# A change to a kernel

A Trainium2 kernel in Tile for eight cores. Each change is traced through the code before it is run; then its result is given, and at the end why.

## The inputs

From the reference program:

~~~python
kernel_name = 'mk_cond_resid_d2_seqx_r4_6ac598'
_drawn_inputs = setup_float32
def setup_float32(seed: int=0):
    np.random.seed(seed)
    _w = jnp.asarray
    def _rec_inputs():
        import jax
        import jax.numpy as jnp
        _rk = jax.random.key(0)
        x = 7.22e-05 + 1 * jax.random.normal(jax.random.fold_in(_rk, 1), (16, 256, 512), jnp.float32)
        _lenS = 256 - jax.random.randint(jax.random.fold_in(_rk, 7), (16,), 0, max(1, 256 // 4) + 1, jnp.int32)
        _lenS2 = 256 - jax.random.randint(jax.random.fold_in(_rk, 8), (16,), 0, max(1, 256 // 4) + 1, jnp.int32)
        cond_2048 = jax.random.bernoulli(jax.random.fold_in(_rk, 11), 0.5063, (16, 512)).astype(jnp.float32)
        return (x, cond_2048)
    x, cond_2048 = _rec_inputs()
    def _L0_cond_setup():
        import jax, jax.numpy as jnp
        import numpy as np
        NH = 8
        NEG = -1e+30
        key = jax.random.key(0)
        k1, k2, k3, k4 = jax.random.split(key, 4)
        B, D, T = (4, 256, 512)
        x = jax.random.normal(k1, (B, D, T), dtype=jnp.float32)
        mask = jax.random.randint(k2, (B, T), 0, 2).astype(jnp.float32)
        lim = float(np.sqrt(6.0 / (D + D)))
        Wq = jax.random.uniform(k3, (D, D), dtype=jnp.float32, minval=-lim, maxval=lim)
        Wo = jax.random.uniform(k4, (D, D), dtype=jnp.float32, minval=-lim, maxval=lim)
        return {'x': x, 'mask': mask, 'Wq': Wq, 'Wo': Wo}
    _L0_cond_all = _L0_cond_setup()
    _L0_cond_in = {k: v for k, v in _L0_cond_all.items() if k in ('Wq', 'Wo')}
    del _L0_cond_all
    def _L1_cond_setup():
        import jax, jax.numpy as jnp
        import numpy as np
        B, T, D = (16, 128, 512)
        key = jax.random.key(0)
        k0, k1, k2, k3 = jax.random.split(key, 4)
        scale = 1.0 / np.sqrt(D)
        return {'initial_state': jax.random.normal(k0, (B, D), jnp.float32), 'inputs': jax.random.normal(k1, (B, T, D), jnp.float32), 'W_ih': jax.random.normal(k2, (D, 3 * D), jnp.float32) * scale, 'W_hh': jax.random.normal(k3, (D, 3 * D), jnp.float32) * scale, 'b_ih': jnp.zeros((3 * D,), jnp.float32), 'b_hh': jnp.zeros((3 * D,), jnp.float32)}
    _L1_cond_all = _L1_cond_setup()
    _L1_cond_in = {k: v for k, v in _L1_cond_all.items() if k in ('W_ih', 'W_hh', 'b_ih', 'b_hh')}
    del _L1_cond_all
    return {'x': x, 'cond_2048': cond_2048, 'L0_cond_Wq': _L0_cond_in['Wq'], 'L0_cond_Wo': _L0_cond_in['Wo'], 'L1_cond_W_ih': _L1_cond_in['W_ih'], 'L1_cond_W_hh': _L1_cond_in['W_hh'], 'L1_cond_b_ih': _L1_cond_in['b_ih'], 'L1_cond_b_hh': _L1_cond_in['b_hh']}
def setup_float32(seed=0):
    import zlib
    import numpy as np
    out = dict(_drawn_inputs(seed))
    spreads = {'L1_cond_b_ih': (0.0, 0.1), 'L1_cond_b_hh': (0.0, 0.1)}
    factors = {}
    for name, (base, spread) in spreads.items():
        noise = np.random.default_rng([zlib.crc32(name.encode()), seed]).standard_normal(out[name].shape)
        drawn = base * np.exp(spread * noise) if base else spread * noise
        out[name] = jnp.asarray(drawn.astype(out[name].dtype))
    for name, factor in factors.items():
        out[name] = (out[name] * factor).astype(out[name].dtype)
    return out
def setup_inputs():
    return {k: jnp.asarray(v).astype(jnp.bfloat16) for k, v in setup_float32(0).items()}
~~~

## The kernel

This version passes the check below.

~~~python
import concourse.bass as bass
from concourse import mybir
BF = mybir.dt.bfloat16
F32 = mybir.dt.float32
I32 = mybir.dt.int32
AF = mybir.ActivationFunctionType
OP = mybir.AluOpType
AX = mybir.AxisListType
ET = mybir.EngineType
PSUM = bass.MemoryType.PSUM
L = 16
C = 16
N = 2 * C
J = 320
MID = J // 2
OFF = -500.0
SCALE = 32.0 ** -0.5
NEG = -1e30 / SCALE
SAFE = 1e26
TOL = 2.0 ** -5
GROUP = [list(range(8))]
GATES = {"r": 0, "z": 1, "n": 2}
ORDER = ("raa naa rba rab nab rbb nba nbb zaa zab ra rb zba zbb "
         "X Pra 1a 2a 1b 2b Pna ca ta Pza Prb Pnb ha cb "
         "tb 3a hb 4a 3b Pzb 4b")
PIECES = ((0, 4), (4, 4), (8, 2), (10, 2), (12, 2), (14, 2))
def input_shard_spec():
    ax = ("core_a", "core_b", "hbm")
    return {"x": (ax, None, None), "cond_2048": (ax, None)}
class K:
    pass
def kernel(tc, ins, outs):
    nc = tc.nc
    s = K()
    s.tc, s.nc, s.out = tc, nc, outs[0]
    x, cond = ins["x"], ins["cond_2048"]
    Wq, Wo = ins["L0_cond_Wq"], ins["L0_cond_Wo"]
    Wih, Whh = ins["L1_cond_W_ih"], ins["L1_cond_W_hh"]
    bih, bhh = ins["L1_cond_b_ih"], ins["L1_cond_b_hh"]
    with tc.tile_pool(name="const", bufs=1) as cp, tc.tile_pool(name="gw", bufs=3) as s.gw, \
            tc.tile_pool(name="pp", bufs=1, space=PSUM) as s.pp:
        s.cp = cp
        s.xn = cp.tile([128, 2, 2, 512], BF, name="xn")
        s.wqn = cp.tile([128, 2, 256], BF, name="wqn")
        s.won = cp.tile([128, 2, 256], BF, name="won")
        s.maskb = cp.tile([128, 2, 512], BF, name="maskb")
        s.condr = cp.tile([2, 512], BF, name="condr")
        s.wih = cp.tile([128, 4, 1536], BF, name="wih")
        s.whh = cp.tile([128, 4, 1536], BF, name="whh")
        s.brow = cp.tile([2, 1536], BF, name="brow")
        s.ident = cp.tile([128, 128], BF, name="ident")
        s.tri = cp.tile([128, 128], BF, name="tri")
        s.ones = cp.tile([128, 512], BF, name="ones")
        s.onesc = cp.tile([128, 1], F32, name="onesc")
        s.flag = cp.tile([1, 4], I32, name="flag")
        s.warm = cp.tile([1, 2], F32, name="warm")
        nc.sync.dma_start(out=s.wqn[:], in_=Wq[:, :].rearrange("(k p) d -> p k d", p=128))
        nc.scalar.dma_start(out=s.xn[:, 0], in_=x[0].rearrange("(k p) t -> p k t", p=128))
        nc.sync.dma_start(out=s.condr[:], in_=cond[:, :])
        nc.sync.dma_start(out=s.maskb[:], in_=cond[:, :].unsqueeze(0).broadcast_to([128, 2, 512]))
        nc.sync.dma_start(out=s.xn[:, 1], in_=x[1].rearrange("(k p) t -> p k t", p=128))
        nc.sync.dma_start(out=s.won[:], in_=Wo[:, :].rearrange("(k p) d -> p k d", p=128))
        nc.sync.dma_start(out=s.brow[0:1, :], in_=bih[:].unsqueeze(0))
        nc.sync.dma_start(out=s.brow[1:2, :], in_=bhh[:].unsqueeze(0))
        nc.sync.dma_start(out=s.wih[:], in_=Wih[:, :].rearrange("(k p) d -> p k d", p=128))
        nc.sync.dma_start(out=s.whh[:], in_=Whh[:, :].rearrange("(k p) d -> p k d", p=128))
        nc.vector.memset(s.ones[:], 1.0)
        nc.vector.memset(s.warm[:], 0.0)
        nc.scalar.activation(s.warm[:, 1:2], s.warm[:, 0:1], AF.Exp)
        nc.gpsimd.memset(s.ident[:], 0.0)
        nc.gpsimd.affine_select(out=s.ident[:], in_=s.ident[:], compare_op=OP.not_equal, fill=1.0, base=0,
                                pattern=[[-1, 128]], channel_multiplier=1)
        nc.gpsimd.affine_select(out=s.tri[:], in_=s.ones[:, 0:128], compare_op=OP.is_ge, fill=0.0, base=0,
                                pattern=[[1, 128]], channel_multiplier=-1)
        s.x1T = cp.tile([128, 4, L, 2, C], BF, name="x1T")
        s.xc = s.x1T[:].rearrange("p k l b c -> p k (l b c)")
        s.gi0 = [cp.tile([128, 4, 4, N], BF, name=f"gi0{a}") for a in range(3)]
        s.gi = cp.tile([128, L - 4, 12, N], BF, name="gi")
        s.wqT = cp.tile([128, 2, 256], BF, name="wqT")
        s.woT = cp.tile([128, 2, 256], BF, name="woT")
        s.V = cp.tile([128, 2, 4, 256], BF, name="V")
        s.bias = cp.tile([128, 12], F32, name="bias")
        s.bhn = cp.tile([128, 4, N], BF, name="bhn")
        s.mcol = cp.tile([128, 4, 2], BF, name="mcol")
        s.need = cp.tile([128, 1], F32, name="need")
        s.H = [cp.tile([128, 2, L, N], BF, name=f"H{i}") for i in range(2)]
        s.E = [[cp.tile([128, 2, 2, C + 1], BF, name=f"E{j}{i}") for i in range(2)] for j in range(3)]
        with tc.tile_pool(name="at", bufs=1) as s.ap, tc.tile_pool(name="aw", bufs=3) as s.aw, \
                tc.tile_pool(name="aps", bufs=6, space=PSUM) as s.sp:
            with tc.manual_schedule(engines={ET.PE, ET.DVE, ET.Activation}):
                attention(s)
        with tc.tile_pool(name="gt", bufs=1) as s.gp, tc.tile_pool(name="gps", bufs=1, space=PSUM) as s.gq:
            gru(s)
def total(s, v, dst):
    ps = s.gq.tile([1, 1], F32, name="psf", tag="pz0")
    s.nc.tensor.matmul(ps[:], v, s.onesc[:], start=True, stop=True)
    s.nc.vector.tensor_copy(dst, ps[:])
def load_flag(s, col):
    return s.nc.values_load(s.flag[0:1, col:col + 1], min_val=0, max_val=1024)
def project(s, ps, l0, l1, ms, bs=(0, 2)):
    o = ps.rearrange("p m (l b c) -> p m l b c", b=2, c=C)[:, :, :, bs[0]:bs[1], :]
    for j, m in enumerate(ms):
        for k in range(4):
            s.nc.tensor.matmul(o[:, j], s.wih[:, k, m * 128:(m + 1) * 128], s.x1T[:, k, l0:l1, bs[0]:bs[1], :],
                               start=k == 0, stop=k == 3)
def gates_of(s, l0, l1, m0, m1):
    a = m0 // 4
    return s.gi0[a][:, l0:l1, m0 - 4 * a:m1 - 4 * a, :] if l0 < 4 else s.gi[:, l0 - 4:l1 - 4, m0:m1, :]
def place(s, eng, ps, l0, l1, ms):
    n = len(ms)
    if eng == "act":
        for j, m in enumerate(ms):
            s.nc.scalar.activation(gates_of(s, l0, l1, m, m + 1)[:, :, 0, :], ps[:, j, :].rearrange("p (l n) -> p l n", n=N),
                                   AF.Identity, bias=s.bias[:, m:m + 1])
    else:
        s.nc.vector.tensor_tensor(gates_of(s, l0, l1, ms[0], ms[0] + n).rearrange("p l m n -> p m l n"),
                                  ps.rearrange("p m (l n) -> p m l n", n=N),
                                  s.bias[:, ms[0]:ms[0] + n].unsqueeze(2).unsqueeze(3).broadcast_to([128, n, l1 - l0, N]),
                                  op=OP.add)
def out_proj(s, ps, ctxT, b, h, part):
    nc = s.nc
    for i in range(2):
        t = slice((2 * h + i) * 128, (2 * h + i + 1) * 128)
        if part != 1:
            for dk in range(2):
                nc.tensor.matmul(ps[:, i, dk * 128:(dk + 1) * 128], s.xn[:, b, dk, t], s.ident[:],
                                 start=i == 0 and dk == 0, stop=False)
            nc.tensor.matmul(ps[:, i, :], ctxT[:, 0, t], s.woT[:, 0, :], start=False, stop=False)
        if part != 0:
            nc.tensor.matmul(ps[:, i, :], ctxT[:, 1, t], s.woT[:, 1, :], start=False, stop=i == 1)
def put_x1T(s, ps, b, h, engs):
    for i in range(2):
        f = s.nc.scalar.copy if engs[i] == "act" else s.nc.vector.tensor_copy
        f(s.x1T[:, 2 * h + i, :, b, :], ps[:, i, :].rearrange("p (c l) -> p l c", l=L))
def attention(s):
    tc, nc, ap, aw, pp, sp, V = s.tc, s.nc, s.ap, s.aw, s.pp, s.sp, s.V
    vec, act, pool, pe = nc.vector, nc.scalar, nc.gpsimd, nc.tensor
    big = lambda: sp.tile([128, 512], F32, name="s1")
    bank = lambda tag="mm": pp.tile([128, 512], F32, name="pu", tag=tag)
    copy = {"act": act.copy, "dve": vec.tensor_copy}
    jrow = ap.tile([128, 384], BF, name="jrow")
    jcol = ap.tile([128, 4], F32, name="jcol")
    mean = ap.tile([128, 1], BF, name="mean")
    Sel = ap.tile([128, 2, 4, 384], BF, name="Sel")
    SelT = [ap.tile([128, 3, 512], BF, name=f"SelT{b}") for b in range(2)]
    qc = [ap.tile([128, 2, 384], BF, name=f"qc{b}") for b in range(2)]
    Vc = [ap.tile([128, 2, 8, 33], BF, name=f"Vc{b}") for b in range(2)]
    V3 = [ap.tile([128, 4, 2, 33], BF, name=f"V3{b}") for b in range(2)]
    ctx = [ap.tile([128, 3, 256], BF, name=f"ctx{b}") for b in range(2)]
    vm = [ap.tile([128, 2], F32, name=f"vm{b}") for b in range(2)]
    off = [ap.tile([128, 512], BF, name=f"off{b}") for b in range(2)]
    ctxT = [ap.tile([128, 2, 512], BF, name=f"ctxT{b}") for b in range(2)]
    rcs = ap.tile([128, 2, 4, 3, 2, 1], F32, name="rcs")
    pool.iota(jrow[:, 0:J], pattern=[[1, J]], base=-MID, channel_multiplier=0, allow_small_or_imprecise_dtypes=True)
    pool.iota(jrow[:, J:384], pattern=[[1, 384 - J]], base=256 - MID, channel_multiplier=0, allow_small_or_imprecise_dtypes=True)
    pool.iota(jcol[:, 0:2], pattern=[[128, 2]], base=1, channel_multiplier=1, allow_small_or_imprecise_dtypes=True)
    for h in range(2):
        r = slice(64 * h, 64 * h + 64)
        pool.iota(jcol[r, 3:4], pattern=[[0, 1]], base=257, channel_multiplier=1, allow_small_or_imprecise_dtypes=True)
    pool.iota(jcol[:, 2:3], pattern=[[0, 1]], base=J - 127, channel_multiplier=1, allow_small_or_imprecise_dtypes=True)
    pool.memset(jcol[0:64, 2:3], -1000.0)
    pool.memset(mean[:], 1.0 / 512)
    pool.memset(s.onesc[:], 1.0)
    for b in range(2):
        pool.memset(V3[b][:], 0.0)
        pool.memset(ctx[b][0:64, 2, :], 0.0)
    wp = big()
    def warm(n, f=512):
        for _ in range(n):
            pe.matmul(wp[:, 0:f], s.ones[:, 0:128], s.ones[:, 0:f], start=True, stop=True)
    def select(b):
        for k in range(4):
            vec.tensor_scalar(Sel[:, b, k, :], jrow[:], rcol[:, k, b:b + 1], None, op0=OP.is_equal)
    def turn(src, dst, eng):
        pt = sp.tile([128, 2, 256], BF, name="pt", tag="s1")
        for dk in range(2):
            for ek in range(2):
                pe.transpose(pt[:, dk, ek * 128:(ek + 1) * 128], src[:, ek, dk * 128:(dk + 1) * 128], s.ident[:])
        copy[eng](dst[:], pt[:])
    def values(b, engs):
        for i in range(2):
            ps = big()
            for t in range(2):
                tb = 2 * i + t
                for dk in range(2):
                    pe.matmul(ps[:, 256 * t:256 * t + 256], s.xn[:, b, dk, tb * 128:(tb + 1) * 128], s.wqT[:, dk, :],
                              start=dk == 0, stop=dk == 1)
            copy[engs[i]](V[:, b, 2 * i:2 * i + 2, :], ps[:].rearrange("p (t e) -> p t e", t=2))
    def pack_q(b, e, eng):
        ps = big()
        for k in range(4):
            pe.matmul(ps[:, 0:384], V[:, b, k, 128 * e:128 * e + 128], Sel[:, b, k, :], start=k == 0, stop=k == 3)
        copy[eng](qc[b][:, e, :], ps[:, 0:384])
    def pack_v(b, eng):
        pt = sp.tile([128, 3, 256], BF, name="ptv", tag="s1")
        for jt in range(3):
            for e in range(2):
                pe.transpose(pt[:, jt, e * 128:(e + 1) * 128], qc[b][:, e, jt * 128:(jt + 1) * 128], s.ident[:])
        copy[eng](Vc[b][:, :, :, 0:32], pt[:, 0:2].rearrange("p t (h d) -> p t h d", h=8))
        v = pt[:, 2].rearrange("p (g q d) -> p g q d", q=2, d=32)
        for q in range(2):
            copy[eng](V3[b][64 * q:64 * q + 64, :, q, 0:32], v[64 * q:64 * q + 64, :, q, :])
    def mean_v(b):
        ps = big()
        for e in range(2):
            for k in range(4):
                pe.matmul(ps[:, e:e + 1], V[:, b, k, 128 * e:128 * e + 128], mean[:], start=k == 0, stop=k == 3)
        vec.tensor_copy(vm[b][:], ps[:, 0:2])
    def start():
        mc = s.mcol[:].rearrange("p (i k) b -> p i k b", i=2)
        for i in range(2):
            pool.memset(s.E[0][i][:], 0.0)
            for j in range(3):
                pool.tensor_copy(s.E[j][i][:, :, :, 0], mc[:, i])
    R = {}
    def ranks(b):
        r = R[b] = aw.tile([128, 512], F32, name="r")
        vec.tensor_tensor_scan(r[:], s.ones[:], s.maskb[:, b], 0.0, op0=OP.mult, op1=OP.add)
    def count(b):
        last = R[b][:, 511:512]
        for t in range(2):
            vec.tensor_tensor(Vc[b][:, t, :, 32:33], jcol[:, t:t + 1].unsqueeze(2).broadcast_to([128, 8, 1]),
                              last.unsqueeze(2).broadcast_to([128, 8, 1]), op=OP.is_le)
        for q in range(2):
            h = slice(64 * q, 64 * q + 64)
            vec.tensor_tensor(V3[b][h, :, q, 32:33], jcol[h, 3:4].unsqueeze(2).broadcast_to([64, 4, 1]),
                              last[h].unsqueeze(2).broadcast_to([64, 4, 1]), op=OP.is_le)
    def spread(b):
        pool.tensor_scalar(off[b][:], s.maskb[:, b], -1.0, 1.0, op0=OP.mult, op1=OP.add)
        r2 = aw.tile([128, 512], F32, name="r2")
        pool.tensor_tensor(r2[:], R[b][:], s.maskb[:, b], op=OP.mult)
        for jt in range(3):
            pool.tensor_scalar(SelT[b][:, jt, :], r2[:], jcol[:, jt:jt + 1], None, op0=OP.is_equal)
    P = {}
    def score(*us):
        todo = []
        for b, e, u in us:
            p = P[b, e, u] = aw.tile([128, 2, J], BF, name="P", bufs=10)
            for i in range(2):
                ps = big()
                todo.append((p[:, i, :], ps))
                if u == 0:
                    for q in range(2):
                        j = 32 * (2 * i + q)
                        pe.matmul(ps[64 * q:64 * q + 64, 0:J], qc[b][j:j + 32, e, 256:J], qc[b][j:j + 32, e, 0:J],
                                  start=True, stop=True, tile_position=(j, 64 * q))
                else:
                    j, kt = 64 * ((u - 1) // 2) + 32 * i, (u - 1) % 2
                    pe.matmul(ps[:, 0:J], qc[b][j:j + 32, e, kt * 128:(kt + 1) * 128], qc[b][j:j + 32, e, 0:J],
                              start=True, stop=True, tile_position=(j, 0))
        for p, ps in todo:
            act.activation(p, ps[:, 0:J], AF.Exp, scale=SCALE)
    starts = (0, 128, J - 128)
    def weigh(b, e, i):
        pc = pp.tile([128, 3, 2, 33], F32, name="pc", tag="mm" if i else "pc")
        g = 2 * e + i
        for t, o in enumerate(starts):
            pe.matmul(pc[:, t], P[b, e, 0][:, i, o:o + 128], V3[b][:, g], start=True, stop=False)
            for kt in range(2):
                for q in range(2):
                    pe.matmul(pc[:, t, q, :], P[b, e, 1 + 2 * i + kt][:, q, o:o + 128], Vc[b][:, kt, 2 * g + q, :],
                              start=False, stop=kt == 1 and q == 1)
        rc = rcs[:, b, g]
        vec.reciprocal(rc, pc[:, :, :, 32:33])
        o = ctx[b][:, :, 64 * g:64 * g + 64].rearrange("p t (q d) -> p t q d", q=2)
        for p, t in ((slice(0, 128), slice(0, 2)), (slice(64, 128), slice(2, 3))):
            n, m = p.stop - p.start, t.stop - t.start
            vec.tensor_tensor(o[p, t], pc[p, t, :, 0:32], rc[p, t].broadcast_to([n, m, 2, 32]), op=OP.mult)
    def unpack(b, e):
        o = big()
        for jt in range(3):
            pe.matmul(o[:], ctx[b][:, jt, e * 128:(e + 1) * 128], SelT[b][:, jt, :], start=jt == 0, stop=jt == 2)
        for c in (slice(0, 256), slice(256, 512)) if e else (slice(0, 512),):
            vec.scalar_tensor_tensor(ctxT[b][:, e, c], off[b][:, c], vm[b][:, e:e + 1], o[:, c], op0=OP.mult, op1=OP.add)
    def project_out(b, h, engs):
        o = big()[:].rearrange("p (i d) -> p i d", i=2)
        out_proj(s, o, ctxT[b], b, h, 2)
        put_x1T(s, o, b, h, engs)
    def small():
        ps = big()[:, 0:24].rearrange("p (m o) -> p m o", o=2)
        for m in range(12):
            pe.matmul(ps[:, m, :], s.brow[:, m * 128:(m + 1) * 128], s.ones[0:2, 0:2] if m < 8 else s.ident[0:2, 0:2],
                      start=True, stop=True)
        vec.tensor_copy(s.bias[:], ps[:, :, 0])
        vec.tensor_copy(s.bhn[:], ps[:, 8:12, 1:2].broadcast_to([128, 4, N]))
    warm(6)
    turn(s.wqn, s.wqT, "act")
    ps = pp.tile([128, 2, 4, 2], F32, name="psm", tag="pc")
    for k in range(4):
        pe.matmul(ps[:, 0, k, :], s.condr[:, k * 128:(k + 1) * 128], s.ident[0:2, 0:2], start=True, stop=True)
    vec.tensor_copy(s.mcol[:], ps[:, 0])
    rcol = ap.tile([128, 4, 2], F32, name="rcol")
    wcol = ap.tile([128, 4, 2], F32, name="wcol")
    vec.tensor_scalar(wcol[:], s.mcol[:], -2 * OFF, OFF, op0=OP.mult, op1=OP.add)
    warm(1, 256)
    for k in range(4):
        pe.matmul(ps[:, 1, k, :], s.tri[:], s.mcol[:, k, :], start=True, stop=k == 0)
        for i in range(k):
            pe.matmul(ps[:, 1, k, :], s.ones[:, 0:128], s.mcol[:, i, :], start=False, stop=i == k - 1)
    vec.scalar_tensor_tensor(rcol[:], ps[:, 1], -1.0 - MID, wcol[:], op0=OP.add, op1=OP.min)
    cmax = ap.tile([128, 4], F32, name="cmax")
    select(0)
    values(0, ("act", "dve"))
    values(1, ("act", "act"))
    select(1)
    pack_q(0, 0, "act")
    pack_q(0, 1, "act")
    ranks(0)
    score((0, 0, 0), (0, 0, 1))
    pack_v(0, "dve")
    count(0)
    spread(0)
    mean_v(0)
    pack_q(1, 0, "dve")
    score((0, 0, 2), (0, 0, 3))
    pack_q(1, 1, "dve")
    ranks(1)
    weigh(0, 0, 0)
    score((0, 0, 4), (0, 1, 0))
    pack_v(1, "dve")
    mean_v(1)
    count(1)
    spread(1)
    start()
    score((0, 1, 1), (0, 1, 2))
    weigh(0, 0, 1)
    turn(s.won, s.woT, "dve")
    score((0, 1, 3), (0, 1, 4))
    weigh(0, 1, 0)
    unpack(0, 0)
    score((1, 0, 0), (1, 0, 1))
    small()
    weigh(0, 1, 1)
    score((1, 0, 2), (1, 0, 3))
    unpack(0, 1)
    weigh(1, 0, 0)
    score((1, 0, 4), (1, 1, 0))
    project_out(0, 0, ("dve", "dve"))
    score((1, 1, 1), (1, 1, 2))
    weigh(1, 0, 1)
    project_out(0, 1, ("dve", "dve"))
    score((1, 1, 3), (1, 1, 4))
    act.activation(s.warm[:, 1:2], P[1, 1, 4][0:1, 1, 0:1], AF.Sigmoid)
    weigh(1, 1, 0)
    unpack(1, 0)
    gates = [(f().rearrange("p (m n) -> p m n", m=4), range(a, a + 4))
             for f, a in ((lambda: big()[:], 0), (lambda: big()[:], 4), (lambda: bank("pc")[:], 8))]
    for p, ms in gates[0:1]:
        project(s, p, 0, 4, ms, (0, 1))
    weigh(1, 1, 1)
    vec.tensor_reduce(cmax[:, 0:1], rcol[:], axis=AX.XY, op=OP.max)
    for p, ms in gates[1:3]:
        project(s, p, 0, 4, ms, (0, 1))
    unpack(1, 1)
    Z = [f()[:].rearrange("p (i d) -> p i d", i=2) for f in (bank, big)]
    for h in range(2):
        out_proj(s, Z[h], ctxT[1], 1, h, 0)
    for h in range(2):
        out_proj(s, Z[h], ctxT[1], 1, h, 1)
        put_x1T(s, Z[h], 1, h, ("act", "act") if h else ("dve", "dve"))
    for (p, ms), eng in zip(gates, ("dve", "dve", "act")):
        project(s, p, 0, 4, ms, (1, 2))
        place(s, eng, p, 0, 4, ms)
    m1 = ap.tile([128, 8], F32, name="m1")
    r1 = ap.tile([128, 48], F32, name="r1")
    mc = s.mcol[:].rearrange("p k b -> p (k b)")
    rv = rcs[:].rearrange("p b g t q o -> p (b g t q o)")
    vec.scalar_tensor_tensor(m1[:], mc, 1.0, mc, op0=OP.subtract, op1=OP.mult)
    vec.tensor_reduce(cmax[:, 1:2], m1[:], axis=AX.X, op=OP.max, apply_absolute_value=True)
    vec.tensor_scalar(cmax[:, 0:1], cmax[:, 0:1], J - 0.5 - MID, None, op0=OP.is_gt)
    vec.tensor_scalar(cmax[:, 1:2], cmax[:, 1:2], 0.0, None, op0=OP.is_gt)
    vec.tensor_scalar(r1[:], rv, 2.0, None, op0=OP.is_le)
    vec.scalar_tensor_tensor(r1[:], rv, 1.0 / SAFE, r1[:], op0=OP.is_ge, op1=OP.mult)
    vec.tensor_reduce(cmax[:, 2:3], r1[:], axis=AX.X, op=OP.min)
    vec.tensor_scalar(cmax[:, 2:3], cmax[:, 2:3], 0.5, None, op0=OP.is_lt)
    vec.reduce_max(s.need[:], cmax[:, 0:3], axis=AX.X)
def attention_max(s):
    tc, nc, pp = s.tc, s.nc, s.gq
    with tc.tile_pool(name="mt", bufs=1) as mp, tc.tile_pool(name="mw", bufs=2) as mw:
        wqp = mp.tile([128, 2, 4, 2, 64], BF, name="wqp")
        qa = mp.tile([128, 2, 4, 512], BF, name="qa")
        ka = mp.tile([128, 2, 4, 512], BF, name="ka")
        xm = mp.tile([128, 2, 2, 512], BF, name="xm")
        nrow = mp.tile([1, 2, 512], BF, name="nrow")
        orow = mp.tile([1, 4, 512], BF, name="orow")
        ctx = mp.tile([128, 2, 4, 256], BF, name="ctxm")
        ctxT = mp.tile([128, 2, 2, 512], BF, name="ctxTm")
        V = mp.tile([128, 8, 8, 33], BF, name="Vm")
        nc.vector.memset(V[:, :, :, 32:33], 1.0)
        nc.vector.tensor_copy(V[:, :, :, 0:32], s.V[:].rearrange("p b t (h d) -> p (b t) h d", d=32))
        nc.vector.memset(orow[:], 1.0)
        nc.vector.memset(wqp[:], 0.0)
        for dk in range(2):
            nc.vector.tensor_copy(wqp[:, dk, :, :, 0:32], s.wqT[:, dk, :].rearrange("p (g s d) -> p g s d", g=4, s=2))
        nc.vector.tensor_scalar(nrow[:], s.maskb[0:1], NEG * -1.0, NEG, op0=OP.mult, op1=OP.add)
        for b in range(2):
            nc.vector.tensor_tensor(xm[:, b], s.xn[:, b], s.maskb[:, b:b + 1, :].broadcast_to([128, 2, 512]), op=OP.mult)
            for g in range(4):
                ps = pp.tile([128, 512], F32, name="ps1", tag="pr0")
                for dk in range(2):
                    nc.tensor.matmul(ps[:], wqp[:, dk, g].rearrange("p s d -> p (s d)"), xm[:, b, dk, :],
                                     start=dk == 0, stop=dk == 1)
                for q in range(2):
                    r = slice(64 * q, 64 * q + 32)
                    nc.vector.tensor_copy(ka[r, b, g, :], ps[r, :])
                    nc.vector.tensor_copy(qa[r, b, g, :], ka[r, b, g, :])
            for base in (32, 96):
                nc.sync.dma_start(out=ka[base:base + 1, b], in_=nrow[:, b:b + 1, :].broadcast_to([1, 4, 512]))
                nc.sync.dma_start(out=qa[base:base + 1, b], in_=s.maskb[0:1, b:b + 1, :].broadcast_to([1, 4, 512]))
                nc.sync.dma_start(out=ka[base + 1:base + 2, b], in_=orow[:])
        for b in range(2):
            for g in range(4):
                mx = mw.tile([128, 2, 4], F32, name="mx")
                for q in range(2):
                    r = slice(64 * q, 64 * q + 33)
                    for qt in range(4):
                        s1 = pp.tile([128, 512], F32, name="s1", tag=f"pr{qt % 2}")
                        nc.tensor.matmul(s1[:], qa[r, b, g, qt * 128:(qt + 1) * 128], ka[r, b, g, :], start=True, stop=True)
                        nc.vector.reduce_max(mx[:, q, qt:qt + 1], s1[:], axis=AX.X)
                nm = mw.tile([128, 8], BF, name="nm")
                nc.vector.tensor_scalar(nm[:], mx[:].rearrange("p s q -> p (s q)"), -1.0, None, op0=OP.mult)
                pt = pp.tile([8, 128], BF, name="ptm", tag="pn0")
                nc.tensor.transpose(pt[:], nm[:], s.ident[:])
                nmT = mw.tile([8, 128], BF, name="nmT")
                nc.vector.tensor_copy(nmT[:], pt[:])
                P = mw.tile([128, 4, 2, 512], BF, name="Pm", bufs=1)
                for q in range(2):
                    r = slice(64 * q, 64 * q + 34)
                    nc.sync.dma_start(out=qa[64 * q + 33:64 * q + 34, b, g].rearrange("o (q k) -> o q k", q=4),
                                      in_=nmT[4 * q:4 * q + 4, :])
                    for kt in range(4):
                        s2 = pp.tile([128, 512], F32, name="s2m", tag=f"pz{kt % 2}")
                        nc.tensor.matmul(s2[:], ka[r, b, g, kt * 128:(kt + 1) * 128], qa[r, b, g, :], start=True, stop=True)
                        nc.scalar.activation(P[:, kt, q], s2[:], AF.Exp, scale=SCALE)
                pc = pp.tile([128, 4, 2, 33], F32, name="pcm", tag="pn1")
                for q in range(2):
                    for qt in range(4):
                        for kt in range(4):
                            nc.tensor.matmul(pc[:, qt, q, :], P[:, kt, q, qt * 128:(qt + 1) * 128], V[:, 4 * b + kt, 2 * g + q, :],
                                             start=kt == 0, stop=kt == 3)
                rc = mw.tile([128, 4, 2, 1], F32, name="rcm")
                nc.vector.reciprocal(rc[:], pc[:, :, :, 32:33])
                nc.vector.tensor_tensor(ctx[:, b, :, 64 * g:64 * g + 64].rearrange("p t (q d) -> p t q d", q=2),
                                        pc[:, :, :, 0:32], rc[:].broadcast_to([128, 4, 2, 32]), op=OP.mult)
        for b in range(2):
            for ek in range(2):
                pt = pp.tile([128, 512], BF, name="ptc", tag=f"pz{ek}")
                for tb in range(4):
                    nc.tensor.transpose(pt[:, tb * 128:(tb + 1) * 128], ctx[:, b, tb, ek * 128:(ek + 1) * 128], s.ident[:])
                nc.vector.tensor_copy(ctxT[:, b, ek, :], pt[:])
            for h in range(2):
                ps = pp.tile([128, 2, 256], F32, name="pom", tag=f"pr{h}")
                out_proj(s, ps[:], ctxT[:, b], b, h, 2)
                put_x1T(s, ps[:], b, h, ("act", "dve"))
        for g in range(4):
            for a in range(3):
                ps = pp.tile([128, 4, 4 * N], F32, name="pgm", tag=f"pz{a % 2}")
                ms = range(4 * a, 4 * a + 4)
                project(s, ps[:], 4 * g, 4 * g + 4, ms)
                place(s, "dve", ps[:], 4 * g, 4 * g + 4, ms)
def gru(s):
    tc, nc, gp, gw, pp, gq, xc = s.tc, s.nc, s.gp, s.gw, s.pp, s.gq, s.xc
    H, E = s.H, s.E
    O = [gp.tile([32 * n, 512 if l + n < L else 520], BF, name=f"O{l}") for l, n in PIECES]
    every = [gp.tile([32 * n, 8, 512 if l + n < L else 520], BF, name=f"every{l}") for l, n in PIECES]
    nc.gpsimd.memset(O[-1][:], 0.0)
    def preload(t, a, i):
        p = gq.tile([128, 2, N], F32, name=f"p{'rzn'[a]}{i}")
        m = a * 4 + 2 * i
        src = gates_of(s, t, t + 1, m, m + 2)[:, 0] if a < 2 else s.bhn[:, 2 * i:2 * i + 2, :]
        nc.tensor.matmul(p[:], s.ident[:], src, start=True, stop=False)
        return p
    def run(seq):
        v = lambda a: a[:].rearrange("p k (b c) -> p k b c", b=2)
        with tc.manual_schedule(engines={ET.PE, ET.DVE, ET.Activation}):
            ahead = {(a, i): preload(seq[0][0], a, i) for i in range(2) for a in (0, 2, 1)}
            for j, (t, hin, hout, after) in enumerate(seq):
                ps, cnt, w = dict(ahead), {}, {}
                for tok in ORDER.split():
                    if tok == "X":
                        rest = after(t) if after else []
                    else:
                        step(t, j, seq, ps, ahead, cnt, w, tok, hin, hout, v)
                for f in rest:
                    f()
    def step(t, j, seq, ps, ahead, cnt, w, tok, hin, hout, v):
        if tok[0] == "P":
            a, i = GATES[tok[1]], "ab".index(tok[2])
            if j + 1 < len(seq):
                ahead[a, i] = preload(seq[j + 1][0], a, i)
            return
        if len(tok) == 3:
            a, i, h = GATES[tok[0]], "ab".index(tok[1]), "ab".index(tok[2])
            for m in range(2):
                for k in (2 * h, 2 * h + 1):
                    c = cnt[a, i] = cnt.get((a, i), 0) + 1
                    o = (a * 4 + 2 * i + m) * 128
                    nc.tensor.matmul(ps[a, i][:, m, :], s.whh[:, k, o:o + 128], hin[h][:, k % 2], start=False, stop=c == 8)
            return
        op, i = tok[0], "ab".index(tok[1])
        if op != "4":
            w[tok] = gw.tile([128, 2, N], F32 if op == "r" else BF, name=f"w{op}{i}")
        g = lambda o: w[f"{o}{tok[1]}"]
        if op == "r":
            nc.scalar.activation(w[tok][:], ps[0, i][:], AF.Sigmoid)
        elif op == "c":
            nc.scalar.activation(w[tok][:], ps[1, i][:], AF.Sigmoid, scale=-1.0)
        elif op == "1":
            nc.vector.tensor_tensor(w[tok][:], ps[2, i][:], g("r")[:], op=OP.mult)
        elif op == "2":
            nc.vector.tensor_tensor(w[tok][:], g("1")[:], gates_of(s, t, t + 1, 8 + 2 * i, 10 + 2 * i)[:, 0], op=OP.add)
        elif op == "t":
            nc.scalar.activation(w[tok][:], g("2")[:], AF.Tanh)
        elif op == "h":
            nc.vector.scalar_tensor_tensor(v(w[tok]), v(g("c")), 1.0, hin[i], op0=OP.subtract, op1=OP.mult)
        elif op == "3":
            nc.vector.tensor_tensor(w[tok][:], g("c")[:], g("t")[:], op=OP.mult)
        else:
            nc.vector.tensor_tensor(hout[i], v(g("3")), v(g("h")), op=OP.subtract)
    def at(t):
        return [H[i][:, :, t, :].rearrange("p k (b c) -> p k b c", b=2) for i in range(2)]
    def sweep(Ein, Eout, after=None):
        return [(t, [e[:, :, :, 0:C] for e in Ein] if t == 0 else at(t - 1),
                 [e[:, :, :, 1:C + 1] for e in Eout] if t == L - 1 and Eout else at(t), after) for t in range(L)]
    def jump(ends, starts, dm, or_):
        d = gw.tile([128, 2, 2, 2, C - 1], F32, name="d")
        for i in range(2):
            nc.vector.tensor_tensor(d[:, i], ends[i][:, :, :, 0:C - 1], starts[i][:, :, :, 1:C], op=OP.subtract)
        mx = gw.tile([128, 1], F32, name="mx")
        nc.vector.tensor_reduce(mx[:], d[:].rearrange("p i a b c -> p (i a b c)"), axis=AX.X, op=OP.max, apply_absolute_value=True)
        nc.vector.scalar_tensor_tensor(dm, mx[:], TOL, or_[:], op0=OP.is_gt, op1=OP.max)
    od = s.out[:, :, :].rearrange("r c t -> (r c) t").rearrange("(r n l) t -> l n r t", r=8, l=L)
    def send(dst, src):
        with tc.collective(replica_groups=GROUP, shared_outs=[dst[:]], sems=1) as cc:
            (recv,) = cc.sems
            cc.remote_dma_broadcast_einops(dst[:], src[:], remote_sem=recv, repeat="R p f -> S p R f")
            cc.wait_inc(recv, 16, acquire=[dst[:]])
    def piece(i):
        l, n = PIECES[i]
        cut = i == len(PIECES) - 1
        parts = []
        for h in range(2 if cut else 1):
            ks = range(2 * h, 2 * h + 2) if cut else range(4)
            po = pp.tile([32 * n, len(ks), 128], F32, name="po", tag="pc" if h else "mm")
            for j, k in enumerate(ks):
                nc.tensor.matmul(po[:, j, :], xc[:, k, l * N:(l + n) * N], s.ident[:], start=True, stop=False)
                nc.tensor.matmul(po[:, j, :], H[k // 2][:, k % 2, l:l + n, :].rearrange("p l n -> p (l n)"), s.ident[:],
                                 start=False, stop=True)
            parts.append((O[i][0:32 * n, ks[0] * 128:(ks[-1] + 1) * 128], po[:].rearrange("p k d -> p (k d)")))
        def rest():
            for o, p in parts:
                nc.scalar.copy(o, p)
            send(every[i], O[i])
        return rest
    def store(i):
        l, n = PIECES[i]
        for q in range(n):
            nc.sync.dma_start(out=od[l + q], in_=every[i][32 * q:32 * q + 32, :, 0:512])
    def first(t):
        if t >= 12:
            return []
        m = 3 * (t % 4)
        g = 4 * (t // 4 + 1)
        ps = pp.tile([128, 3, 4 * N], F32, name="psg", tag="pc" if t % 2 else "mm")
        project(s, ps[:], g, g + 4, range(m, m + 3))
        return [lambda: place(s, "dve", ps[:], g, g + 4, range(m, m + 3))]
    def second(t):
        for i, (l, n) in enumerate(PIECES):
            if t == l + n:
                return [piece(i)] + ([lambda: store(i - 1)] if i else [])
        return []
    run(sweep(E[0], E[1], first) + sweep(E[1], None, second))
    doubt = gw.tile([128, 1], F32, name="doubt")
    jump(at(L - 1), E[1], doubt[:], s.need)
    total(s, doubt[:], O[-1][0:1, 512:513])
    piece(len(PIECES) - 1)()
    for i in range(len(PIECES) - 2, len(PIECES)):
        store(i)
    bad = gw.tile([1, 1], F32, name="bad")
    nc.vector.reduce_sum(bad[:], every[-1][0:1, :, 512], axis=AX.X)
    nc.vector.tensor_copy(s.flag[:, 1:2], bad[:])
    again = load_flag(s, 1)
    with tc.If(again > 0):
        for i in range(2):
            nc.vector.tensor_copy(E[2][i][:, :, :, 1:C + 1], at(L - 1)[i])
        total(s, s.need[:], s.flag[:, 0:1])
        need = load_flag(s, 0)
        with tc.If(need > 0):
            attention_max(s)
            for i in range(2):
                nc.vector.memset(E[2][i][:, :, :, 1:C + 1], 0.0)
        run(sweep(E[2], E[1]))
        bad2 = gw.tile([128, 1], F32, name="bad2")
        none = gw.tile([128, 1], F32, name="none")
        nc.vector.memset(none[:], 0.0)
        jump([e[:, :, :, 1:C + 1] for e in E[1]], E[2], bad2[:], none)
        total(s, bad2[:], s.flag[:, 2:3])
        more = load_flag(s, 2)
        with tc.If(more > 0):
            with tc.For_i(0, C // 2, 1):
                run(sweep(E[1], E[2]) + sweep(E[2], E[1]))
        for i in range(2):
            nc.vector.tensor_copy(at(L - 1)[i], E[1][i][:, :, :, 1:C + 1])
        for i in range(len(PIECES)):
            piece(i)()
            store(i)
~~~

## The check

Each version is built for the chip and then run in the instruction-level simulator with its race detector on. The run must end, and the outputs must be finite and agree with the reference within bounds. A version can fail by a data race, a semaphore race, a deadlock, NaN or inf, wrong values, a read of memory that it has not written, or a refusal by the build. The simulator fills memory that was never written with NaN and refuses most reads of bytes that still belong to an earlier tile. Tile gives a tile its slot at its first write; tiles of one tag take their slots in the order in which the code first writes them, while other ready work may be reordered; a deadlock over slots is found when the kernel is built.

## Change 1, to the kernel above

~~~diff
--- before.py
+++ after.py
@@ -535,17 +535,25 @@
             (recv,) = cc.sems
             cc.remote_dma_broadcast_einops(dst[:], src[:], remote_sem=recv, repeat="R p f -> S p R f")
             cc.wait_inc(recv, 16, acquire=[dst[:]])
+    PO = {}
+    def piece_x(i):
+        l, n = PIECES[i]
+        cut = 2 if i == len(PIECES) - 1 else 1
+        for h in range(cut):
+            ks = range(4 * h // cut, 4 * (h + 1) // cut)
+            po = PO[i, h] = pp.tile([32 * n, len(ks), 128], F32, name="po", tag="pc" if h else "mm")
+            for j, k in enumerate(ks):
+                nc.tensor.matmul(po[:, j, :], xc[:, k, l * N:(l + n) * N], s.ident[:], start=j == 0, stop=False)
     def piece(i):
         l, n = PIECES[i]
-        cut = i == len(PIECES) - 1
+        cut = 2 if i == len(PIECES) - 1 else 1
         parts = []
-        for h in range(2 if cut else 1):
-            ks = range(2 * h, 2 * h + 2) if cut else range(4)
-            po = pp.tile([32 * n, len(ks), 128], F32, name="po", tag="pc" if h else "mm")
+        for h in range(cut):
+            ks = range(4 * h // cut, 4 * (h + 1) // cut)
+            po = PO[i, h]
             for j, k in enumerate(ks):
-                nc.tensor.matmul(po[:, j, :], xc[:, k, l * N:(l + n) * N], s.ident[:], start=True, stop=False)
                 nc.tensor.matmul(po[:, j, :], H[k // 2][:, k % 2, l:l + n, :].rearrange("p l n -> p (l n)"), s.ident[:],
-                                 start=False, stop=True)
+                                 start=False, stop=j == len(ks) - 1)
             parts.append((O[i][0:32 * n, ks[0] * 128:(ks[-1] + 1) * 128], po[:].rearrange("p k d -> p (k d)")))
         def rest():
             for o, p in parts:
@@ -565,13 +573,17 @@
         project(s, ps[:], g, g + 4, range(m, m + 3))
         return [lambda: place(s, "dve", ps[:], g, g + 4, range(m, m + 3))]
     def second(t):
+        rest = []
         for i, (l, n) in enumerate(PIECES):
+            if t == l + n - 1:
+                piece_x(i)
             if t == l + n:
-                return [piece(i)] + ([lambda: store(i - 1)] if i else [])
-        return []
+                rest = [piece(i)] + ([lambda i=i: store(i - 1)] if i else [])
+        if t == L - 1:
+            rest.append(lambda: jump(at(L - 1), E[1], doubt[:], s.need))
+        return rest
+    doubt = gw.tile([128, 1], F32, name="doubt")
     run(sweep(E[0], E[1], first) + sweep(E[1], None, second))
-    doubt = gw.tile([128, 1], F32, name="doubt")
-    jump(at(L - 1), E[1], doubt[:], s.need)
     total(s, doubt[:], O[-1][0:1, 512:513])
     piece(len(PIECES) - 1)()
     for i in range(len(PIECES) - 2, len(PIECES)):
@@ -602,5 +614,6 @@
         for i in range(2):
             nc.vector.tensor_copy(at(L - 1)[i], E[1][i][:, :, :, 1:C + 1])
         for i in range(len(PIECES)):
+            piece_x(i)
             piece(i)()
             store(i)
~~~

### Trace

1. The hunks, in the diff's order.
 - New dictionary `PO` and new `piece_x(i)`: it allocates `po` (PSUM pool `pp`, tag "mm", or "pc" for the second half of the last piece) and issues the `xc` matmuls with `start=j == 0, stop=False`.
 - `piece(i)`: takes `PO[i, h]` instead of allocating, keeps only the `H` matmuls, `start=False, stop=j == len(ks) - 1`; `cut` is now 2 or 1.
 - `second(t)`: calls `piece_x(i)` at `t == l + n - 1`, collects `rest`, and appends the `jump` at `t == L - 1`.
 - `doubt` is allocated before `run`; the call of `jump` after `run` is gone.
 - The redo branch calls `piece_x(i)` before `piece(i)()`.

2. Index arithmetic of `ks`. For pieces 0 to 4, `cut` is 1 and `ks = range(0, 4)`. For piece 5, `cut` is 2: h=0 gives `range(0, 2)`, h=1 gives `range(2, 4)`. These equal the old ranges, and the slice `O[i][0:32 * n, ks[0] * 128:(ks[-1] + 1) * 128]` is unchanged: columns 0..255 and 256..511. Shapes: piece 0 is [128, 4, 128] F32, 2 KiB per partition, one bank; piece 5 has two tiles of [64, 2, 128], 1 KiB each, each padded to its own bank.

3. Accumulate bits. Does the single `start` clear enough, and does it destroy a sum? For piece 0 the PE order is x(k=0, start), x(k=1), x(k=2), x(k=3), later H(k=0..3). By the Trainium skill's PSUM page, `first_mm` clears the bits of the whole 2 KiB bank over the quadrants written. The output has 128 partitions (or 64 for n=2), so the cleared quadrants are exactly those the other matmuls write. x(k=1) writes columns 128..255 whose bits are clear, so it overwrites and sets them. Each H(k) then finds set bits and adds. No second `start` hits the bank before the H matmuls.
   Had `start=True` stayed on each k, the x part of earlier columns would have lost its bits before H was added, because the x loop now completes before the H loop begins. `start=j == 0` is what avoids that. Sums are right.
   For piece 5, each half has its own bank and its own j=0 start, so h=1 also begins clean. `stop` falls on j=3, or on j=1 for a half, always the last matmul before the read.

4. When each piece is opened and finished in the second sweep. PIECES end at 4, 8, 10, 12, 14, 16.
 - t=3: `piece_x(0)`; t=4: `piece(0)`.
 - t=7: `piece_x(1)`; t=8: `piece(1)`, `store(0)`.
 - t=9: `piece_x(2)`; t=10: `piece(2)`, `store(1)`.
 - t=11: `piece_x(3)`; t=12: `piece(3)`, `store(2)`.
 - t=13: `piece_x(4)`; t=14: `piece(4)`, `store(3)`.
 - t=15: `piece_x(5)`; after `run`, `piece(5)`, then `store(4)` and `store(5)`.
   Every `PO` key is set before it is read. Since each n is at least 2, no step both opens one piece and finishes another. The lambda binds `i=i`, needed now that the loop continues after the match; without that binding i would end at 5. `store` indices are the old ones.

5. Slot deadlock on "mm" and "pc". Pool `pp` has bufs=1, so a new `po` waits for the last reader of the previous tile. Could PE wait on something behind itself? `piece_x(1)` at t=7 needs piece 0's `nc.scalar.copy(o, p)`, which sits in the ACT queue at the end of step 4 and needs PE matmuls of steps 3 and 4 only. Among the tightest is t=15: `piece_x(5)` needs the copy of piece 4, queued on ACT at the end of step 14 and fed by the H matmuls at token X of step 14. Nothing in that chain needs a step 15 instruction.
   At the start: `first(10)` used "mm" and `first(11)` used "pc"; both were read by `place(..., "dve")` at the end of steps 10 and 11 of the first sweep. So t=3 of the second sweep finds "mm" free, and t=15 finds "pc" free. Between `piece_x(i)` and `piece(i)` no other tile of either tag is written: `first` belongs to the first sweep, and `preload` uses pool `gq`. The holding time is longer but the order in the tag is unchanged.

6. Is the bank touched by another engine meanwhile? From the x matmuls to the H matmuls only PE writes `po`; ACT reads after the last one through the tracked dependency. The Trainium skill states that matmuls start and complete in program order, so x lands before H adds. The gate tiles sit in `gq`: `pr0`, `pr1`, `pz0`, `pz1`, `pn0`, `pn1`, six other banks beside the two of `pp`. No collision.

7. Data of the early x matmuls. `xc` is the view of `s.x1T`, written by `put_x1T` in `attention` and, in the redo branch, possibly in `attention_max`. In the main path all of x1T exists before the first sweep projects from it. In the redo branch `piece_x(i)` is called after the `If(need > 0)` block and after the sweeps, so it reads rewritten values. Reuse of a stale `PO` is excluded: that loop sets every key again before `piece(i)`.

8. Slots in the redo loop. `piece_x(0)`, `piece(0)()`, then `piece_x(1)`: its first write waits on the ACT copy of piece 0, which precedes it in code. Piece 5 takes "mm" and "pc", the latter last read by the copy of the main path's piece 5, before the `If`. `attention_max` allocates from `s.gq`, not `pp`. It closes.

9. The moved `jump`. Does it run before H at step 15 is finished? `rest = after(t)` is collected at token X, but `for f in rest: f()` runs after the whole ORDER, hence after `4a` and `4b`. At t=15 of the second sweep `hout` is `at(t)` because Eout is None, so `at(L - 1)` is written by `4a`/`4b` just before. `d` then subtracts `E[1][..., 1:C]`, which the first sweep wrote at its t=15 and the second sweep does not alter. `s.need` was written in `attention`. The read-after-write on DVE is between tracked tiles, so the semaphores are generated.

10. Names and storage for `doubt`. The lambda refers to `doubt`, assigned before `run`; Python finds it. Its slot is taken at the write by `scalar_tensor_tensor(dm, ...)` in `jump`, and `total(s, doubt[:], ...)` reads it after `run`. Tags `d`, `mx` and `doubt` are the ones used before, so gw grows by nothing. The list from `second(15)` holds just this lambda. The first sweep uses `first`, so `jump` is called once there.

11. `total` after `run`. It takes tag `pz0`; the last `pz0` tile is that of step 15, read by `ca`, with no preload since `j + 1 < len(seq)` fails. It writes O[-1] column 512, disjoint from the columns copied by `piece(5)`, and precedes the send. In code order PE has x of piece 5, total, H of piece 5, in three different banks; total's `start` clears only its own bank. A PSUM tile opened inside `manual_schedule` and finished outside remains tracked through its accesses.

12. Weighing. The riskiest access is the early group held in "mm" from one step to the next, with one `start` for four column blocks. It is closed by `start=j == 0` with the bank-wide clear, and by the fact that no other tile of that tag is written between the two calls. The relocated `jump` reads after `4b`. No race, cycle, stale read or illegal operand came out, so the forecast is a pass; the remaining doubt is the builder's handling of an open group across the end of `manual_schedule`.

Verdict before the run: it passes the check (chance of passing: 92 in 100).

### Result

The version passed the check.

## Why change 1 passed

A near version read memory that it had not written, or went out of bounds:

~~~text
concourse.bass_interp.WorkerFailure: Worker process crashed during simulation: 1 (exit code 1), 2 (exit code 1), 3 (exit code 1), 4 (exit code 1), 5 (exit code 1), 6 (exit code 1), 7 (exit code 1), 8 (exit code 1)
Worker 1 raised RuntimeError: Attempt to read data for sbuf tensor every12_888 (id: 100) accessed memory that's potentially conflicting with
- P_505 (line 238, id: 78)
- P_512 (line 238, id: 79)
- P_560 (line 238, 
~~~

From that version to this one:

~~~diff
--- before.py
+++ after.py
@@ -579,5 +579,5 @@
                 piece_x(i)
             if t == l + n:
-                rest = [piece(i)] + ([lambda: store(i - 1)] if i else [])
+                rest = [piece(i)] + ([lambda i=i: store(i - 1)] if i else [])
         if t == L - 1:
             rest.append(lambda: jump(at(L - 1), E[1], doubt[:], s.need))
~~~

The weakest place is the closure in `second`. `rest` is now collected inside a loop that goes on after the match, and the lambdas run only after `second(t)` has returned. With `lambda: store(i - 1)`, `i` is looked up at the call, when the loop has ended at 5. Every such store therefore becomes `store(4)`, first at t=8, where `store(0)` was meant. `store(4)` reads `every[4]`, the [64, 8, 512] tile named `every12`, which is first filled by `send(every[4], O[4])` at t=14. The original returned from inside the loop, which froze `i` at the matching piece.

The near version's message fits: it refuses a read of `every12_888` as conflicting with `P_505` and others, attention tiles from a pool already closed. Bytes nobody had yet written under the new name were still theirs. The message does not name the store; that the t=8 DMA made the read is likely, since the two versions differ only in `lambda i=i: store(i - 1)`. The default binds the value at creation, a Python rule visible in the code.

The sums hold because `start=j == 0` clears the bank once and each bank's later matmuls overwrite, then add, as the Trainium skill's PSUM page states.

On a chip. No chip run of this version is shown, and a pass in the simulator leaves that open.

The trace in hindsight. Step 4 decided it: "without that binding i would end at 5". It named the exact fault of the near version, though not which tile would be read too early.

Step 11 is false in "in three different banks". Piece 5 uses two banks for its halves, and its x and H matmuls share them, so with `pz0` there are three banks in all, but x and H are not in different ones. The conclusion about `total`'s `start` stands.

The result settles, for the build and the simulator, step 12's doubt about an open group crossing the end of `manual_schedule`.

To carry over. When an early `return` in a loop becomes a collected list, check each lambda that captures the loop variable and runs after the loop: bind the value, or work out which buffer the final value makes it read.
